# A change to a kernel

A Trainium2 kernel in raw Bass. Each change is traced through the code before it is run; then its result is given, and at the end why.

## The inputs

From the reference program:

~~~python
kernel_name = 'mk_macaron_d2_jaxref_r8_16af80'
~~~

The reference program's inputs, by name, type and shape:

~~~text
L0_attn_x: float32 [4, 1024, 128]
L0_attn_Wqkv: float32 [384, 128]
L0_attn_Wout: float32 [128, 128]
L0_attn_bout: float32 [128]
L0_ffn_router_w: float32 [8, 128]
L0_ffn_expert_bias: float32 [8]
L0_ffn_w1: float32 [8, 256, 128]
L0_ffn_w3: float32 [8, 256, 128]
L0_ffn_w2: float32 [8, 128, 256]
L0_ffn_sw1: float32 [2, 256, 128]
L0_ffn_sw3: float32 [2, 256, 128]
L0_ffn_sw2: float32 [2, 128, 256]
L1_attn_in_proj_weight: float32 [3072, 128]
L1_attn_in_proj_bias: float32 [3072]
L1_attn_out_proj_weight: float32 [128, 1024]
L1_attn_out_proj_bias: float32 [128]
L1_ffn_w_gate: float32 [352, 128]
L1_ffn_w_up: float32 [352, 128]
L1_ffn_w_down: float32 [128, 352]
~~~

## The kernel

This version passes the check below. Parts that the changes do not touch are left out, as marked.

~~~python
import concourse.bass as bass
from concourse import mybir
from contextlib import ExitStack
F32 = mybir.dt.float32
F32R = mybir.dt.float32r
ALU = mybir.AluOpType
ACT = mybir.ActivationFunctionType
AX = mybir.AxisListType
P = 128
D = 128
NT = 32
QT = 4
W = QT * P
# ... lines 14 to 42 left out
    def sb(self, name, shape, dt=F32):
        return self.stack.enter_context(self.nc.sbuf_tensor(f"{self.name}_{name}", shape, dt))
# ... lines 45 to 49 left out
def need(engine, sem, n):
    if not isinstance(n, int) or n > 0:
        engine.wait_ge(sem, n)
# ... lines 53 to 67 left out
        last = nc.vector.bn_aggr(mv[:, 2 * k:2 * k + 2], stats[:, 6 * k:6 * k + 6])
# ... lines 69 to 105 left out
def norm_transposed(nc, C, name, load, natural=False, router=None):
    X, ident, xh, xl = C["X"], C["ident"], C["xh"], C["xl"]
    with Scope(nc, name) as s:
# ... lines 109 to 127 left out
        with nc.Block() as block:
# ... lines 129 to 157 left out
            def _(act):
# ... lines 159 to 162 left out
                def tiles(k):
# ... lines 164 to 172 left out
            def _(pe):
                load.tensor(pe)
                def tiles(k):
# ... lines 176 to 197 left out
    def __init__(self, engine, sem, base=0):
        self.engine, self.sem, self.base, self.n = engine, sem, base, 0
# ... lines 200 to 219 left out
RING = 4
# ... lines 221 to 230 left out
def moe_stage(nc, C, name, Wt, turn, fp4=None):
    X, ident, xh, xl, rank = C["X"], C["ident"], C["xh"], C["xl"], C["rank"]
# ... lines 233 to 243 left out
    with Scope(nc, name) as s:
        XN = s.sb("XN", [P, NT, ROW + 2])
        XO, TAG = (0, 2), (D, 0)
        list_of = lambda j: j // LIST_TILES
        rest, rested = s.sb("rest", [P, NT]), s.sem("rested")
        before, slot_ids = s.sb("before", [P, P]), s.sb("slot_ids", [1, LIST_TILES])
# ... lines 250 to 258 left out
        tiles, cum, base = s.sb("tiles", [P, 8]), s.sb("cum", [P, 8]), s.sb("base", [P, 8])
# ... lines 260 to 289 left out
        xq_loaded = [s.sem(f"xq_loaded{u}") for u in range(RING)]
# ... lines 291 to 308 left out
        with nc.Block() as block:
            @block.sync
            def _(sp):
# ... lines 312 to 335 left out
                for q in range(QUADS):
                    if q == LIST_TILES // QT:
                        sp.wait_ge(sent2, SENT)
                    if q >= RING:
                        sp.wait_ge(y_sent[q % RING], landed(q % RING, q // RING))
                    if q == LIST_TILES // QT + RING:
                        load_back(0)
                    rows_of = xs_dram[q * W:q * W + tiles_of(q) * P, :]
                    sp.dma_start(xq[q % RING][:, 0:tiles_of(q), :], rows_of.rearrange("(j p) c -> p j c", p=P)).then_inc(xq_loaded[q % RING], 16)
# ... lines 345 to 350 left out
            def _(pool):
# ... lines 352 to 373 left out
                for j in range(SLOT_TILES):
                    q = j // QT
                    pool.wait_ge(yq_kept, j + 1)
                    pool.wait_ge(xq_loaded[q % RING], 16 * (q // RING + 1))
                    g_.indirect_dma_start(y_dram, bass.IndirectOffsetOnAxis(xq[q % RING][:, j % QT, TAG[list_of(j)]:TAG[list_of(j)] + 1].bitcast(I32), 0),
                                          yq[q % RING][:, j % QT, :], None).then_inc(y_sent[q % RING], 16)
            @block.tensor
            def _(pe):
                mm = nc.tensor.matmul
                def shared_gate_up(n):
# ... lines 384 to 392 left out
                    for wt, xv, a, b in ((wh, xh, True, False), (wh, xl, False, False), (wl, xh, False, True)):
                        last = mm(up_of(n % 2), wt[:, o + HID:o + HID + P], xv[:, xw], start=a, stop=b)
                    last.then_inc(up_ready, 1)
                def shared_down(n):
# ... lines 397 to 401 left out
                    mm(po[:, :], w2[:, o:o + D], h[n % 2][:, :], start=(i == 0), stop=(i == NCHUNK - 1)).then_inc(h_used, 1)
# ... lines 403 to 409 left out
                for k in range(NW // 2):
# ... lines 411 to 418 left out
                    for u in range(2):
                        w = 2 * k + u
                        pe.wait_ge(copied, w + 1)
                        for j in range(QT):
                            last = mm(pm[:, (w * QT + j) * 8:(w * QT + j) * 8 + 8], xt[u][:, j * P:(j + 1) * P], Wt.rw[:, :], start=True, stop=True)
# ... lines 424 to 429 left out
                for n in range(ND):
# ... lines 431 to 433 left out
                    if n in (0, COUNT2):
# ... lines 435 to 439 left out
                        mm(pm[:, 0:NT * 8], ones[:, :], cv, start=True, stop=True, skip_group_check=True)
                        mm(pm[:, NT * 8:2 * NT * 8], before[:, :], cv, start=True, stop=True, skip_group_check=True).then_inc(summed, 1)
# ... lines 442 to 444 left out
                def turn_rows(q):
                    pe.wait_ge(xq_loaded[q % RING], 16 * (q // RING + 1))
# ... lines 447 to 449 left out
                    for j in range(tiles_of(q)):
                        o = XO[list_of(q * QT + j)]
                        last = nc.tensor.transpose(tp[0][:, j * P:(j + 1) * P], xq[q % RING][:, j, o:o + D], ident[:, :])
                    last.then_inc(q_turned, 1)
                def gate_up(r, es):
# ... lines 455 to 460 left out
                    for u in range(2):
                        c = slice((2 * (r % 2) + u) * P, (2 * (r % 2) + u + 1) * P)
                        for xv, wt, a, b in ((xqh, wh, True, False), (xql, wh, False, False), (xqh, wl, False, True)):
                            last = mm(gu[r % 2][:, u, :], xv[q % 2][:, c], wt[:, bass.ds(es[u] * GU, GU)], start=a, stop=b)
# ... lines 465 to 473 left out
                def down(r, es):
# ... lines 475 to 478 left out
                    for u in range(2):
                        o = u * P
                        for c in range(HC):
                            last = mm(results[r % 2][:, o:o + P], hT[r % 2][:, u, c, :], w2[:, bass.ds(es[u] * (HC * D) + c * D, D)], start=(c == 0), stop=(c == HC - 1), skip_group_check=True)
# ... lines 483 to 500 left out
                if fp4:
# ... lines 502 to 505 left out
                    for bank, i in ((tp[0], 0), (pm, 1)):
                        for c, (a, k) in enumerate(IC):
                            o = (3 * i + c) * P
                            nc.tensor.transpose(bank[:, a:a + k], fw[0:k, o:o + P], ident[0:k, 0:k])
                    for c, (a, k) in enumerate(IC):
# ... lines 511 to 514 left out
            def _(act):
# ... lines 516 to 519 left out
                for w in range(NW):
# ... lines 521 to 525 left out
                    if w == 3:
                        act.wait_ge(sgu_loaded, 16)
                        c = slice(E_ROUTED * GU, E_ALL * GU)
                        a.activation(wh[:, c], raw[:, c], ACT.Copy).then_inc(w_high, 1)
                for n in range(ND):
                    if n == GATES_AT:
                        act.wait_ge(gap_ready, 1)
                        a.activation(ex[:, :], dif[:, :], ACT.Exp).then_inc(exp_ready, 1)
# ... lines 534 to 558 left out
                def keep(j):
# ... lines 560 to 562 left out
                    if j % QT == 0:
                        need(act, y_sent[q % RING], landed(q % RING, q // RING))
                    a.activation(yq[q % RING][:, j % QT, :], results[r % 2][:, (j % 2) * P:(j % 2 + 1) * P], ACT.Copy,
                                 scale=xq[q % RING][:, j % QT, TAG[list_of(j)] + 1:TAG[list_of(j)] + 2]).then_inc(yq_kept, 1)
# ... lines 567 to 578 left out
            def _(dve):
# ... lines 580 to 584 left out
                def normalise(w):
                    for j in range(QT):
                        t = w * QT + j
                        v.tensor_scalar(XN[:, t, 2:2 + D], X[:, t * D:(t + 1) * D], mv[:, 2 * t:2 * t + 1], rstd[:, t:t + 1],
# ... lines 589 to 597 left out
                def add_back(w):
                    dve.wait_ge(y_turned, w + 1)
                    xw = X[:, w * W:(w + 1) * W]
# ... lines 601 to 606 left out
                for w in range(NW):
# ... lines 608 to 610 left out
                    if w == 5:
                        low_weights(slice(E_ROUTED * GU, E_ALL * GU), 1)
                rankv = rank[:, :].unsqueeze(1).to_broadcast([P, NT, 8])
                def largest(src, m, one, k):
                    st.done(v.tensor_reduce(m[:, :], src[:, :, :], AX.X, ALU.max))
                    st.done(v.tensor_tensor(eq[:, :, :], src[:, :, :], wide(m), ALU.is_equal))
                    st.done(v.tensor_tensor(eq[:, :, :], eq[:, :, :], rankv, ALU.mult))
                    st.done(v.tensor_reduce(r1[:, :], eq[:, :, :], AX.X, ALU.max))
                    v.tensor_tensor(one[:, :, :], eq[:, :, :], wide(r1), ALU.is_equal).then_inc(counted, 1)
                    dve.wait_ge(counted, k + 1)
                def order(k, hidden_at):
# ... lines 622 to 626 left out
                    st.done(v.tensor_scalar(tiles[:, :], iv[:, :, NT - 1], 1.0 / P, 0.5 - 0.5 / P, ALU.mult, ALU.add))
                    shared_hidden(hidden_at)
                    st.done(v.tensor_scalar(tiles[:, :], tiles[:, :], ROUND, None, ALU.add))
                    st.done(v.tensor_scalar(tiles[:, :], tiles[:, :], ROUND, float(P), ALU.subtract, ALU.mult))
                    st.done(v.tensor_tensor_scan(cum[:, :], ones[:, 0:8], tiles[:, :], 0.0, ALU.mult, ALU.add))
                    st.count(v.tensor_tensor(base[:, :], cum[:, :], tiles[:, :], ALU.subtract))
                    st.done(v.tensor_tensor(pos[:, :, :], pos[:, :, :], pm[:, NT * 8:2 * NT * 8].rearrange("p (t e) -> p e t", e=8), ALU.add))
                    st.done(v.tensor_tensor(pos[:, :, :], pos[:, :, :], base[:, :].unsqueeze(2).to_broadcast([P, 8, NT]), ALU.add))
                def position(one, p, k):
                    st.done(v.tensor_tensor(one[:, :, :], one[:, :, :], pos[:, :, :].rearrange("p e t -> p t e"), ALU.mult))
                    st.done(v.tensor_reduce(p[:, :], one[:, :, :], AX.X, ALU.add))
                    v.tensor_scalar(dest[:, k, :], p[:, :], float(k * LIST_TILES * P), None, ALU.add).then_inc(dest_ready, 1)
                def owners(k, hidden_at):
                    st.done(v.tensor_tensor(below[:, :, :], cum[0:1, :].unsqueeze(1).to_broadcast([1, LIST_TILES, 8]),
                                            slot_ids[:, :].unsqueeze(2).to_broadcast([1, LIST_TILES, 8]), ALU.is_le))
                    st.done(v.tensor_reduce(owner[:, :], below[:, :, :], AX.X, ALU.add))
# ... lines 643 to 678 left out
                def low(q):
                    dve.wait_ge(q_high, q + 1)
                    c = slice(0, tiles_of(q) * P)
# ... lines 682 to 693 left out
                def quantise_weights(n):
                    dve.wait_ge(f_step, 1 + n)
                    U = mybir.dt.uint32
                    if n == 0:
                        dve.wait_ge(f_loaded, 7 * 16)
                        v.tensor_reduce(fam[:, :], fwb, AX.X, ALU.max, apply_absolute_value=True).then_inc(f_step, 1)
# ... lines 700 to 717 left out
                for r in range(PAIRS):
# ... lines 719 to 725 left out
                    if ADD_FIRST <= r < ADD_FIRST + NT // QT:
                        i = r - ADD_FIRST
                        dve.wait_ge(back[0][i * QT * PARTS // NT], 16)
                        for t in range(i * QT, (i + 1) * QT):
                            c = slice(t * D, (t + 1) * D)
                            v.scalar_tensor_tensor(X[:, c], YB[0][:, c], g1[:, t:t + 1], X[:, c], ALU.mult, ALU.add).then_inc(first_added, 1)
# ... lines 732 to 739 left out
                for part in range(PARTS + 1):
                    if part < PARTS:
                        c = slice(part * NT * D // PARTS, (part + 1) * NT * D // PARTS)
                        dve.wait_ge(back[1][part], 16)
                        v.tensor_tensor(X[:, c], X[:, c], YB[1][:, c], ALU.add).then_inc(added, 1)
# ... lines 745 to 755 left out
    def __init__(self, engine, sem, base, src, y, m, am, sc, rs, used=None):
# ... lines 757 to 761 left out
def fp4_quantize(nc, s):
    v = nc.vector
    U = mybir.dt.uint32
    s.st.done(v.tensor_reduce(s.am, s.src, AX.X, ALU.max, apply_absolute_value=True))
# ... lines 766 to 782 left out
def fp4_stage(nc, C, name, Wt, out=None):
    X, ident = C["X"], C["ident"]
    with Scope(nc, name) as s:
# ... lines 786 to 792 left out
        blocks_of = lambda n: slice(0 if n >= LAG else HB, HB + XB if n < NP2 else HB)
# ... lines 794 to 804 left out
        with nc.Block() as block:
            @block.sync
            def _(sp):
                if out is not None:
                    for k in range(NP2):
                        c = slice(k * TP2 * D, (k + 1) * TP2 * D)
                        sp.wait_ge(x_updated, k + 1)
                        sp.dma_start(out[:, c], X[:, c]).then_inc(stored, 16)
                    sp.wait_ge(stored, 16 * NP2)
            @block.vector
            def _(dve):
# ... lines 816 to 828 left out
                def add_back(k):
                    dve.wait_ge(down_ready, k + 1)
                    xs = X[:, bass.ds(k * TP2 * D, TP2 * D)]
# ... lines 832 to 861 left out
            def _(act):
# ... lines 863 to 866 left out
                def normalise(k, first):
                    if not first:
                        need(act, qstep, QSTEPS * (k - 1) + SRC_READ)
                    for j in range(TP2):
                        t = k * TP2 + j
                        a.activation(xn.rearrange("p n b -> p (n b)")[:, j * D:(j + 1) * D], X[:, bass.ds(t * D, D)],
                                     ACT.Identity, bias=shift[:, bass.ds(t, 1)], scale=rstd[:, bass.ds(t, 1)]).then_inc(xn_ready, 1)
# ... lines 874 to 989 left out
def attention1_stage(nc, C, name, load):
    X, ident, xh, xl, mask16, mask2 = C["X"], C["ident"], C["xh"], C["xl"], C["mask16"], C["mask2"]
# ... lines 992 to 997 left out
    with Scope(nc, name) as s:
# ... lines 999 to 1010 left out
        q_ready, k_ready, q_kept, k_kept, s_ready, masked, reduced = (
            s.sem(x) for x in ("q_ready", "k_ready", "q_kept", "k_kept", "s_ready", "masked", "reduced"))
        v_ready, v_kept, x_copied, expanded, t_ready, t_kept, pv_ready, a_kept, o_done, o_added = (
            s.sem(x) for x in ("v_ready", "v_kept", "x_copied", "expanded", "t_ready", "t_kept", "pv_ready", "a_kept", "o_done", "o_added"))
        zeroed, soft, shifted, exp_done, p_ready, bias_added, wl_ready = (
            s.sem(x) for x in ("zeroed", "soft", "shifted", "exp_done", "p_ready", "bias_added", "wl_ready"))
        def slots(engine, slot):
            def at(w):
                for r in range(8):
                    slot(w, r, (lambda lag: True) if not isinstance(w, int) else (lambda lag, i=8 * w + r: 0 <= i - lag < NU))
# ... lines 1021 to 1026 left out
        with nc.Block() as block:
            @block.tensor
            def _(pe):
                mm = nc.tensor.matmul
                def split3(out, wcols, x_hi, x_lo, stationary_x):
                    for wt, xx, a, b in ((Wt["wh"], x_hi, True, False), (Wt["wh"], x_lo, False, False), (Wt["wl"], x_hi, False, True)):
                        lhs, rhs = (xx, wt[:, wcols]) if stationary_x else (wt[:, wcols], xx)
                        last = mm(out, lhs, rhs, start=a, stop=b)
                    return last
                def slot(w, r, on):
                    i = 8 * w + r
                    if on(L_QK):
# ... lines 1039 to 1043 left out
                        split3(pq[:, :], slice(r * P, (r + 1) * P), xh[:, xs], xl[:, xs], False).then_inc(q_ready, 1)
                        need(pe, k_kept, 2 * j)
                        split3(pk[:, :], slice(INNER1 + r * P, INNER1 + (r + 1) * P), xh[:, xs], xl[:, xs], False).then_inc(k_ready, 1)
# ... lines 1047 to 1054 left out
                    if on(L_V):
# ... lines 1056 to 1063 left out
                        split3(pV[:, :], slice(c0, c0 + 512), xsh[:, gp * P:(gp + 1) * P], xsl[:, gp * P:(gp + 1) * P], True).then_inc(v_ready, 1)
                    if on(L_OUT):
# ... lines 1066 to 1071 left out
                        for c in range(4):
                            last = mm(pO[:, 0:D], ab[:, c * P:(c + 1) * P], Wt["wo"][:, (4 * u + c) * D:(4 * u + c + 1) * D],
                                      start=(u == 0 and c == 0), stop=(u == 1 and c == 3))
                        last.then_inc(o_done, 1)
                    if on(L_S):
# ... lines 1077 to 1080 left out
                        need(pe, masked, j)
                        for gp in range(QT):
                            for g in range(2):
                                o = gp * P + g * 64
                                last = mm(pS[g * 64:(g + 1) * 64, gp * P:(gp + 1) * P].rearrange("p (a k) -> p a k", a=2),
# ... lines 1086 to 1088 left out
                    if on(L_PV):
# ... lines 1090 to 1094 left out
                        for hh in range(8):
                            h0 = (hh % 2) * 64
                            last = mm(pA[h0:h0 + 64, (hh // 2) * P:(hh // 2 + 1) * P], vb[par][:, hh * 64:(hh + 1) * 64],
                                      pt[par][:, hh * P:(hh + 1) * P], start=True, stop=True)
                        last.then_inc(pv_ready, 1)
                slots(pe, slot)
            @block.scalar
            def _(act):
                a = nc.scalar
                def slot(w, r, on):
# ... lines 1105 to 1109 left out
                    if r == 1 and on(2):
                        need(act, shifted, w)
                        a.activation(Ec[:, :, :], Dc[:, :, :], ACT.Exp, scale=DH1 ** -0.5).then_inc(exp_done, 1)
# ... lines 1113 to 1126 left out
                slots(act, slot)
            @block.vector
            def _(dve):
                v = nc.vector
                flat = lambda t: t[:, :, :]
                def slot(w, r, on):
                    i = 8 * w + r
                    if on(L_QK):
                        need(dve, k_ready, i + 1)
                        need(dve, s_ready, i - 1)
                        for par in range(2):
                            o = slice(64 * par, 64 * par + 64)
# ... lines 1139 to 1144 left out
                    if on(L_S):
# ... lines 1146 to 1149 left out
                        v.tensor_tensor(md[:, :, :], pS[:, :].rearrange("p (n b) -> p n b", b=PER),
                                        mask16[:, :].unsqueeze(1).to_broadcast([P, 32, PER]), ALU.mult).then_inc(masked, 1)
                    if on(L_OUT) and (r - L_OUT) % 2 == 1:
# ... lines 1153 to 1156 left out
                        xs = X[:, bass.ds((wt * QT + (r - L_OUT) % 8 // 2) * D, D)]
                        v.tensor_tensor(xs, pO[:, 0:D], xs, ALU.add).then_inc(o_added, 1)
                    if on(L_S):
                        need(dve, masked, j + 1)
                        if rr == 0:
                            need(dve, shifted, w)
                        v.tensor_reduce(Cc[:, :, :].rearrange("p (g h) t -> p g (h t)", g=QT)[:, :, rr * 8:rr * 8 + 8],
                                        md[:, :, :].rearrange("p (g m) b -> p g m b", g=QT), AX.X, ALU.add).then_inc(reduced, 1)
                    if r == 0 and on(1):
# ... lines 1166 to 1168 left out
                        st.done(v.tensor_reduce(mx[:, :], Cc[:, :, :], AX.X, ALU.max))
                        if not isinstance(w, int) or w > 1:
                            need(dve, exp_done, w - 1)
                        v.tensor_tensor(Dc[:, :, :], Cc[:, :, :], b(mx), ALU.subtract).then_inc(shifted, 1)
                    if r == 1 and on(2):
                        b = lambda t: t[:, :].unsqueeze(2).to_broadcast([P, QT * HEADS1, SEQ1])
                        st = Steps(dve, soft, 3 * (w - 1) + 1)
                        need(dve, exp_done, w)
                        st.done(v.tensor_reduce(sm[:, :], Ec[:, :, :], AX.X, ALU.add))
# ... lines 1178 to 1184 left out
                slots(dve, slot)
            @block.gpsimd
            def _(pool):
                g = nc.gpsimd
                LE = L_TURN - 1
                def slot(w, r, on):
# ... lines 1191 to 1207 left out
                for u in range(2):
                    c = slice(2 * INNER1 + u * 512, 2 * INNER1 + (u + 1) * 512)
                    g.tensor_tensor(Wt["wl"][:, c], Wt["raw"][:, c], Wt["wh"][:, c].bitcast(F32), ALU.subtract).then_inc(wl_ready, 1)
                xs = X[:, :].rearrange("p (t f) -> p t f", f=D)
                g.tensor_tensor(xs, xs, Wt["bo"][:, :].unsqueeze(1).to_broadcast([P, NT, D]), ALU.add).then_inc(bias_added, 1)
                slots(pool, slot)
HEADS0, DH0 = 16, 8
SEQ0, BATCH0 = 1024, 4
G0 = HEADS0 // 4
KT = SEQ0 // P
# ... lines 1218 to 1222 left out
def attention0_stage(nc, C, name, Wt):
    X, ident, identb, xh, xl = C["X"], C["ident"], C["identb"], C["xh"], C["xl"]
    after_query, identr, rows, headmask = C["after_query"], C["identr"], C["rows"], C["headmask"]
    NG = G0 * BATCH0
    d, wh, wl = C["dram"], Wt.wh, Wt.wl
    with Scope(nc, name) as s:
        V = s.sb("V", [P, NT, HEADS0, DH0 + 1])
        aT = s.sb("aT", [P, NT * P])
        oT, rec, at = s.sb("oT", [P, 512]), s.sb("rec", [P, 16]), s.sb("at", [P, KT, D])
        mv, std, rstd, tmp = oT[:, 0:2 * NT], oT[:, 2 * NT:3 * NT], oT[:, 3 * NT:4 * NT], oT[:, 4 * NT:6 * NT]
        RING = 3
        Q = [s.sb(f"Q{u}", [P, SEQ0], F32R) for u in range(2)]
        QK = [s.sb(f"QK{u}", [P, SEQ0], F32R) for u in range(RING)]
        KM = [s.sb(f"KM{u}", [P, 4, SEQ0], F32R) for u in range(2)]
# ... lines 1237 to 1243 stand in the diff
        pX, pO = [s.ps(f"pX{u}", [P, 512]) for u in range(2)], s.ps("pO", [P, 512])
        raw, bo = Pr[2][:, :, :].rearrange("p h c -> p (h c)")[:, 0:Wt.n], Pr[3][:, 0, 0:D]
        wo = Pr[0][:, 0, 0:D]
        xn, tp, pv = [Pr[u][:, 0, :] for u in range(2)], [pE[u][:, :] for u in range(2)], pE[0][:, :]
        loaded, wo_loaded, w_high, w_low, ones_set, biased = (s.sem(x) for x in ("loaded", "wo_loaded", "w_high", "w_low", "ones_set", "biased"))
# ... lines 1249 to 1257 left out
            s.sem(x) for x in ("ready", "proj_done", "high_done", "split_done", "k0_masked", "k1_masked", "k_first", "q0_masked", "q1_masked", "zeroed"))
        k_masked, q_masked = (k0_masked, k1_masked), (q0_masked, q1_masked)
        sm_ready, maxed, mstep, m_wide, m_turned, m_kept, filled = (
            s.sem(x) for x in ("sm_ready", "maxed", "mstep", "m_wide", "m_turned", "m_kept", "filled"))
# ... lines 1262 to 1277 stand in the diff
        LATE, AT_MAX = 2, 13
        BANK = (0, 1, 1, 1)
        with nc.Block() as block:
            @block.sync
            def _(sp):
                sp.dma_start(raw, d["qkv_w"]).then_inc(loaded, 16)
                sp.dma_start(bo, d["bout"].to_broadcast([P, D])).then_inc(bo_loaded, 16)
                def spread_keys(G, c, done):
                    for h in range(4):
                        r = slice(32 * h, 32 * h + 32)
                        sp.dma_start(KM[G % 2][r, h, c].bitcast(F32), QK[G % RING][r, c].bitcast(F32)).then_inc(done, 16)
                def spread_queries(G, half):
                    need(sp, m_kept, 2 * G + half + 1)
                    need(sp, st_ready, NE * (G - 1) + (NE if half else NE0))
                    for h in range(4):
                        r = slice(32 * h, 32 * h + 32)
                        sp.dma_start(QM[half][r, h, :].bitcast(F32), Q[G % 2][r, half * 512:half * 512 + 512].bitcast(F32)).then_inc(q_masked[half], 16)
                sp.wait_ge(zeroed, 1)
                sp.wait_ge(km_zeroed, 1)
                for half in range(2):
                    sp.wait_ge(split_done, 1 + 2 * half)
                    spread_keys(0, slice(half * 512, half * 512 + 512), k_first if half else k_masked[0])
# ... lines 1300 to 1303 left out
                spread_keys(1, slice(0, SEQ0), k_masked[1])
                sp.wait_ge(zeroed, 4)
                for G in range(NG):
                    spread_queries(G, 1)
                    if G + 2 < NG:
                        sp.wait_ge(split_done, 4 * (G + 2) + 2)
                        sp.wait_ge(sm_ready, NM * (G + 1))
                        spread_keys(G + 2, slice(0, SEQ0), k_masked[G % 2])
                    if G + 1 < NG:
                        spread_queries(G + 1, 0)
                sp.wait_ge(pv_done, NJ * (NG - 1) + NJ - 3)
                sp.dma_start(wo, d["wout"]).then_inc(wo_loaded, 16)
            @block.tensor
            def _(pe):
                mm = nc.tensor.matmul
                def project(G, i):
                    sv, g = G // 4, G % 4
                    c = (1 - i // 2) * G0 * P + g * P
                    xs = slice(sv * SEQ0 + (i % 2) * 512, sv * SEQ0 + (i % 2) * 512 + 512)
                    for w, xx, a, b in ((wh, xh, True, False), (wh, xl, False, False), (wl, xh, False, True)):
                        last = mm(pX[BANK[i]][:, :], w[:, c:c + P], xx[:, xs], start=a, stop=b)
# ... lines 1325 to 1331 left out
                def project_values(w):
                    need(pe, xl_ready, w + 1)
                    need(pe, v_kept, w)
                    for sv in range(BATCH0):
                        c = slice(sv * SEQ0 + w * P, sv * SEQ0 + (w + 1) * P)
                        for xx, ww, a, b in ((xh, wh, True, False), (xl, wh, False, False), (xh, wl, False, True)):
# ... lines 1338 to 1344 stand in the diff
                    elif n == 0:
# ... lines 1346 to 1356 stand in the diff
                    need(pe, m_wide, 2 * (2 * G + half + 1))
                    c = slice(half * 512, half * 512 + 512)
                    mm(pX[0][:, :], identr[:, :], Q[G % 2][:, c], start=True, stop=False, skip_group_check=True)
                    for j in range(4):
                        last = mm(pX[0][:, j * P:(j + 1) * P], mw[:, 4 * half + j, :, :].rearrange("p h c -> p (h c)"), identr[:, :],
# ... lines 1362 to 1378 stand in the diff
                        need(pe, selected, 8 * G + (kt + 1))
                    if kt == 0:
                        need(pe, o_kept, 2 * G + half)
                    for h in range(4):
                        last = mm(pO[32 * h:32 * h + DH0 + 1, lo:512], V[:, (G // 4) * KT + kt, 4 * (G % 4) + h, :],
                                  Pr[j % 4][:, h, lo:512], start=(kt == 0), stop=(kt == 4 * half + 3))
                    last.then_inc(pv_done, 1)
# ... lines 1386 to 1391 left out
                    need(pe, o_normed, 8 * (sv + 1))
                    for j in range(4):
                        last = nc.tensor.transpose(pX[half][:, j * P:(j + 1) * P], at[:, half * 4 + j, :], ident[:, :])
                    last.then_inc(fin_turned, 1)
                def main(G):
# ... lines 1397 to 1402 stand in the diff
                        if e == AT_O1 and G > 0:
                            need(pe, split_done, min(4 * (G + 2), 4 * NG))
                            turn_output(G - 1, 1)
                        if e in AT_FIN and first:
                            need(pe, m_kept, 2 * G + 2)
                            turn_batch(G // 4 - 1, AT_FIN.index(e))
                        if e in AT_K and further:
                            i = AT_K.index(e)
                            if first:
# ... lines 1412 to 1414 left out
                        if e == AT_O0:
                            need(pe, *((split_done, 4 * (G + 2) + 1) if further else (m_kept, 2 * G + 2)))
                            turn_output(G, 0)
                        if e in AT_Q and further:
                            i = AT_Q.index(e)
                            need(pe, split_done, 4 * (G + 2) + 2 + i)
                            project(G + 2, 2 + i)
# ... lines 1422 to 1429 stand in the diff
                            if AT_V[j] - NE == e and G > 0:
                                values(G - 1, j)
                keep_busy(nc, C, pM[1][:, :], 14)
                for w in range(NW):
                    turn_rows(w)
                    keep_busy(nc, C, pM[1][:, :], 2)
# ... lines 1436 to 1443 left out
                for n in range(NM):
                    max_unit(0, n)
# ... lines 1446 to 1450 left out
                    if n == NM0 + 1:
# ... lines 1452 to 1461 left out
                for j in range(NJ):
                    if AT_V[j] >= NE:
# ... lines 1464 to 1471 left out
                for w in range(NW):
                    need(pe, y_added, w - 1)
                    for j in range(QT):
                        t = w * QT + j
                        last = mm(pM[w % 2][:, j * P:(j + 1) * P], aT[:, t * P:(t + 1) * P], wo, start=True, stop=True)
                    last.then_inc(y_ready, 1)
            @block.scalar
            def _(act):
# ... lines 1480 to 1484 left out
                def keep_maximum(G, half):
                    need(act, m_turned, 2 * G + half + 1)
                    a.activation(Q[G % 2][:, half * 512:half * 512 + 512], pX[0][:, :], ACT.Copy).then_inc(m_kept, 1)
                def keep_output(G, half):
                    need(act, pv_done, NJ * G + (NJ if half else 4))
# ... lines 1490 to 1492 left out
                    need(act, fin_turned, 2 * sv + half + 1)
                    a.activation(aT[:, :].rearrange("p (n s b) -> p s n b", s=BATCH0, b=PER)[:, sv:sv + 1, half * 32:half * 32 + 32, :],
                                 pX[half][:, :].rearrange("p (a n b) -> p a n b", a=1, b=PER), ACT.Copy).then_inc(fin_kept, 1)
                def fill_mask(G, n):
                    act.wait_ge(maxed, NM * G + n - 2)
                    a.activation(pM[n % 3][:, :], after_query[:, :], ACT.Copy).then_inc(filled, 1)
                def main(G):
                    more, further, first = G + 1 < NG, G + 2 < NG, G % 4 == 0 and G > 0
# ... lines 1501 to 1512 stand in the diff
                            fill_mask(G + 2, 0)
                        if e == AT_M1:
                            keep_maximum(G, 1)
                        if e == AT_TAKE[1] and G > 0:
                            keep_output(G - 1, 1)
                        if e in AT_K and further:
                            keep_high(G + 2, AT_K.index(e), AT_K.index(e))
                        if e == AT_TAKE[0]:
                            keep_output(G, 0)
                        if e in AT_FIN and first:
                            keep_batch(G // 4 - 1, AT_FIN.index(e))
                        if e in AT_Q and further:
                            keep_high(G + 2, 2 + AT_Q.index(e), 2 + AT_Q.index(e))
                        if e == AT_M0 and more:
# ... lines 1527 to 1530 left out
                def keep_values(w):
                    act.wait_ge(v_ready, w + 1)
                    act.wait_ge(ones_set, 1)
                    a.activation(V[:, :, :, :].rearrange("p (s k) h c -> p s k h c", k=KT)[:, :, w, :, 0:DH0],
                                 pv.rearrange("p (s h c) -> p s h c", s=BATCH0, c=DH0), ACT.Copy).then_inc(v_kept, 1)
# ... lines 1536 to 1538 left out
                a.activation(KM[0][:, 2:4, :], ident[:, 0:1].unsqueeze(2).to_broadcast([P, 2, SEQ0]), ACT.Copy, scale=0.0).then_inc(km_zeroed, 1)
# ... lines 1540 to 1563 left out
            def _(dve):
                v = nc.vector
                def split(G, i, k):
                    need(dve, high_done, 4 * G + k + 1)
                    dst = Q[G % 2] if i // 2 else QK[G % RING]
                    if i // 2:
                        need(dve, st_ready, NE * (G - 2) + (NE0 if i % 2 else 0) + 1 if G >= 2 else 0)
                    else:
                        need(dve, st_ready, NE * (G - RING + 1))
# ... lines 1573 to 1584 stand in the diff
                    v.tensor_reduce(m[:, t, :], parts[:, t, :, :].rearrange("p t k h -> p t h k"), AX.X, ALU.max).then_inc(mstep, 1)
                    need(dve, mstep, 2 * G + half + 1)
                    need(dve, m_turned, 2 * (G - 1) + half + 1)
                    v.tensor_copy(mw[:, t, :, 24], m[:, t, :]).then_inc(m_wide, 1)
                    need(dve, m_wide, 2 * (2 * G + half) + 1)
                    v.tensor_tensor(mw[:, t, :, 25], m[:, t, :], mw[:, t, :, 24].bitcast(F32), ALU.subtract).then_inc(m_wide, 1)
                def output(G, half):
# ... lines 1592 to 1595 left out
                    v.reciprocal(r, o[:, :, :, DH0]).then_inc(rec_done, 1)
# ... lines 1597 to 1600 left out
                    v.tensor_tensor(at[:, 4 * half:4 * half + 4, c:c + 32].rearrange("p q (h d) -> p q h d", h=4), o[:, :, :, 0:DH0],
                                    r.unsqueeze(3).to_broadcast([P, 4, 4, DH0]), ALU.mult).then_inc(o_normed, 1)
                def main(G):
                    more, further = G + 1 < NG, G + 2 < NG
                    for n in range(NM + 1):
                        if n == AT_MAX and more:
# ... lines 1607 to 1609 left out
                        for i in range(2):
                            if n == AT_K[i] + LATE and further:
# ... lines 1612 to 1614 left out
                        for i in range(2):
                            if n == AT_Q[i] + LATE and further:
                                split(G + 2, 2 + i, 2 + i)
                        if n < NM and more:
                            max_unit(G + 1, n)
                    if more:
# ... lines 1621 to 1623 left out
                def normalise(w):
                    need(dve, xt_in_psum, w - 1)
                    for j in range(QT):
                        t = w * QT + j
                        v.tensor_scalar(xn[w % 2][:, j * P:(j + 1) * P], X[:, t * D:(t + 1) * D], mv[:, 2 * t:2 * t + 1], rstd[:, t:t + 1],
# ... lines 1629 to 1645 left out
                for n in range(NM):
                    if n == NM0:
# ... lines 1648 to 1652 left out
                    max_unit(0, n)
# ... lines 1654 to 1658 left out
                for w in range(NW + 1):
                    if w < NW:
                        need(dve, y_ready, w + 1)
                        xs = X[:, w * W:(w + 1) * W]
                        v.tensor_tensor(xs, pM[w % 2][:, :], xs, ALU.add).then_inc(y_added, 1)
                    if w:
                        need(dve, y_added, w)
                        for t in range((w - 1) * QT, w * QT):
                            measure(nc, C, t)
            @block.gpsimd
# ... lines 1669 to 1675 stand in the diff
                pool.wait_ge(xn_ready, NT)
                g_.memset(parts[:, :, :, :], -BIG).then_inc(ready, 1)
                g_.memset(V[:, :, :, DH0:DH0 + 1], 1.0).then_inc(ones_set, 1)
                g_.memset(mw[:, :, :, :].bitcast(F32), 0.0).then_inc(ready, 1)
                for buf in (QM[0], KM[1], QM[1]):
                    g_.memset(buf[:, :, :].bitcast(F32), 0.0).then_inc(zeroed, 1)
                xt = X[:, :].rearrange("p (t f) -> p t f", f=D)
# ... lines 1683 to 1690 left out
def build(nc, d, out):
    with Scope(nc, "k") as s:
        BF16 = mybir.dt.bfloat16
        X = s.sb("X", [P, NT * D])
        C = dict(X=X, stats=s.sb("stats", [P, NT * 6]), ident=s.sb("ident", [P, P]), rank=s.sb("rank", [P, E_ROUTED]),
# ... lines 1696 to 1700 left out
        C["y_sent"] = [s.sem(f"y_sent{u}") for u in range(RING)]
        C["y_dram"] = nc.dram_tensor("slot_results", [2 * TOKENS + SLOTS, D], F32).ap()
        with Scope(nc, "c") as t:
# ... lines 1704 to 1707 left out
            with nc.Block() as block:
                @block.sync
                def _(sp):
                    for part in range(XPARTS):
                        c = slice(part * NT * D // XPARTS, (part + 1) * NT * D // XPARTS)
                        sp.dma_start(X[:, c], d["x"][:, c]).then_inc(x_loaded[part], 16)
# ... lines 1714 to 1742 left out
def kernel(**inputs):
# ... lines 1744 to 1754 left out
    rows = np.stack([0 * r, -1.0 * ((r == 24) | (r == 25)), -1.0 * (r // DH0 == 1), 1.0 * ((r == 24) | (r == 25)) - 1.0 * (r // DH0 == 2)], 1).astype(np.float32)
# ... lines 1756 to 1759 left out
    after = np.where(p[None] > p[:, None], NEG, 0.0).astype(np.float32)
    w0 = a["L0_attn_Wqkv"].T
    qk = np.zeros((D, 2, HEADS0, 4, DH0), np.float32)
    qk[:, :, :, 0:3, :] = w0[:, 0:2 * D].reshape(D, 2, HEADS0, 1, DH0)
# ... lines 1764 to 1789 left out
~~~

## The check

Each version is built for the chip and then run in the instruction-level simulator with its race detector on. The run must end, and the outputs must be finite and agree with the reference within bounds. A version can fail by a data race, a semaphore race, a deadlock, NaN or inf, wrong values, a read of memory that it has not written, or a refusal by the build. The simulator fills memory that was never written with NaN and refuses most reads of bytes that still belong to an earlier tile. The race detector takes semaphore waits and drains, with what follows from them, as order. Queue order serves between TensorE's matmuls and transposes, except in the row-tile case below; on another engine it does not order a compute instruction's write after an earlier compute instruction's read, whatever the distance. It also counts as data races, when nothing orders them, two engines on one PSUM bank and 32-partition quadrant, reads included; two matmuls from different row tiles of one tiling mode into one bank and quadrant; and two Pool instructions in which different Q7 cores both read or both write the same 16 partitions, the cores being counted from each operand's start partition. A wait on an engine's compute instruction covers its earlier compute instructions. Most reads of SBUF or PSUM bytes last written under another tensor's name are refused, padding included.

## Change 1, to the kernel above

~~~diff
--- before.py
+++ after.py
@@ -1237,7 +1237,8 @@
         QM = [s.sb(f"QM{u}", [P, 4, SEQ0 // 2], F32R) for u in range(2)]
         high = s.sb("high", [P, 512], F32R)
         Pr = [s.sb(f"Pr{u}", [P, 4, 512]) for u in range(4)]
-        parts, m = s.sb("parts", [P, KT, KT, 4]), s.sb("m", [P, KT, 4])
+        ON_DIAGONAL, SINGLE, PAIR, NSLOT = 0, 1, 2, 5
+        parts, m = s.sb("parts", [P, KT, NSLOT, 4]), s.sb("m", [P, KT, 4])
         mw = s.sb("mw", [P, KT, 4, 32], F32R)
         pE = [s.ps(f"pE{u}", [P, 512]) for u in range(2)]
         pM = [s.ps(f"pM{u}", [P, 512]) for u in range(3)]
@@ -1262,16 +1263,26 @@
         st_ready, exp_done, selected, pv_done = (s.sem(x) for x in ("st_ready", "exp_done", "selected", "pv_done"))
         o_kept, o_turned, rec_done, o_normed, fin_turned, fin_kept, y_ready, y_added = (
             s.sem(x) for x in ("o_kept", "o_turned", "rec_done", "o_normed", "fin_turned", "fin_kept", "y_ready", "y_added"))
-        MU = [(qt, kb) for qt in range(KT) for kb in range(qt + 1)]
-        NM, NM0 = len(MU), 10
-        DIAG = [n for n in range(NM) if MU[n][0] == MU[n][1]]
-        NJ, EU = 12, []
-        for j in range(NJ):
-            half, kt = (0, j) if j < 4 else (1, j - 4)
-            EU += [(j, half, kt, q) for q in range(max(0, kt - 4 * half), 4)]
-        NE, NE0 = len(EU), sum(1 for u in EU if u[1] == 0)
-        FIRST_OF = [min(e for e in range(NE) if EU[e][0] == j) for j in range(NJ)]
-        LAST_OF = [max(e for e in range(NE) if EU[e][0] == j) for j in range(NJ)]
+        heads_of = lambda pair: slice(2 * pair, 2 * pair + 2)
+        rows_of = lambda pair: slice(64 * pair, 64 * pair + 64)
+        pair_of_keys = lambda qt, i: (((qt, 2 * i, 2),), PAIR + i)
+        diagonals = lambda qt: (((qt, qt, 1), (qt + 1, qt + 1, 1)), ON_DIAGONAL)
+        singles = lambda qt: (((qt, qt - 1, 1), (qt + 2, qt + 1, 1)), SINGLE)
+        MU0 = [pair_of_keys(2, 0), diagonals(0), pair_of_keys(3, 0), diagonals(2), singles(1)]
+        MU1 = [pair_of_keys(4, 0), pair_of_keys(4, 1), diagonals(4), pair_of_keys(5, 0), pair_of_keys(5, 1), pair_of_keys(6, 0), pair_of_keys(6, 1),
+               diagonals(6), pair_of_keys(6, 2), pair_of_keys(7, 0), pair_of_keys(7, 1), pair_of_keys(7, 2), singles(5)]
+        MU = [(pair, tiles, slot) for tiles, slot in MU0 + MU1 for pair in (1, 0)]
+        NM, NM0 = len(MU), 2 * len(MU0)
+        DIAG = [n for n in range(NM) if MU[n][2] == ON_DIAGONAL]
+        NJ = 12
+        EU0 = [((0, 0, 0, 2),), ((0, 0, 2, 2),), ((1, 1, 2, 2),), ((1, 1, 1, 1), (3, 3, 3, 1)), ((2, 2, 2, 2),)]
+        EU1 = [((4 + kt, kt, q, 2),) for kt in range(5) for q in (0, 2)] + [((9, 5, 2, 2),), ((9, 5, 1, 1), (11, 7, 3, 1)), ((10, 6, 2, 2),)]
+        EU = [(half, pair, tiles) for half, units in ((0, EU0), (1, EU1)) for tiles in units for pair in (0, 1)]
+        NE, NE0 = len(EU), 2 * len(EU0)
+        units_of = lambda j: [e for e in range(NE) if any(tile[0] == j for tile in EU[e][2])]
+        FIRST_OF, LAST_OF = [min(units_of(j)) for j in range(NJ)], [max(units_of(j)) for j in range(NJ)]
+        KEY_TILE = [j if j < 4 else j - 4 for j in range(NJ)]
+        CROSS = [max(e for e in units_of(j) for i, kt, q, nq in EU[e][2] if i == j and q <= kt - 4 * EU[e][0] < q + nq) if j < 4 or j >= 8 else None for j in range(NJ)]
         AT_V = (8, 12, 13, 14, 19, 25, 31, 33, 35, 37, 39, 42)
         AT_TAKE = (14, 6)
         AT_M1, AT_O1, AT_FIN, AT_K, AT_O0, AT_Q, AT_M0 = 4, 10, (13, 14), (16, 18), 21, (23, 29), 27
@@ -1338,7 +1349,8 @@
                             last = mm(pv[:, sv * P:(sv + 1) * P], xx[:, c], ww[:, 2 * G0 * P:], start=a, stop=b)
                     last.then_inc(v_ready, 1)
                 def max_unit(G, n):
-                    qt, kb = MU[n]
+                    pair, tiles, slot = MU[n]
+                    hs, r = heads_of(pair), rows_of(pair)
                     if G == 0 and n in (0, NM0):
                         need(pe, split_done, 4 if n else 2)
                         pe.wait_ge(k_first if n else k_masked[0], 64)
@@ -1346,11 +1358,13 @@
                         need(pe, split_done, 4 * (G + 1))
                         need(pe, k_masked[G % 2], 64 * (G // 2 + 1))
                     need(pe, maxed, NM * G + n - 2)
-                    if G and kb == qt:
+                    masked = slot == ON_DIAGONAL
+                    if G and masked:
                         pe.wait_ge(filled, len(DIAG) * (G - 1) + DIAG.index(n) + 1)
-                    last = mm(pM[n % 3][:, :].rearrange("p (h k) -> p h k", h=4), Q[G % 2][:, qt * P:(qt + 1) * P],
-                              KM[G % 2][:, :, kb * P:(kb + 1) * P], start=(G == 0 or kb < qt), stop=(G > 0 or kb < qt), skip_group_check=True)
-                    if G == 0 and kb == qt:
+                    for i, (qt, kb, nk) in enumerate(tiles):
+                        last = mm(pM[n % 3][:, i * 256:i * 256 + 2 * nk * P].rearrange("p (h k) -> p h k", h=2), Q[G % 2][r, qt * P:(qt + 1) * P],
+                                  KM[G % 2][r, hs, kb * P:(kb + nk) * P], start=(i == 0 and not (G and masked)), stop=(i == len(tiles) - 1), skip_group_check=True)
+                    if G == 0 and masked:
                         last = mm(pM[n % 3][:, :], identb[:, :], after_query[:, :], start=False, stop=True, skip_group_check=True)
                     last.then_inc(sm_ready, 1)
                 def turn_maximum(G, half):
@@ -1362,17 +1376,20 @@
                                   start=False, stop=(j == 3), skip_group_check=True)
                     last.then_inc(m_turned, 1)
                 def exp_unit(G, e):
-                    j, half, kt, q = EU[e]
+                    half, pair, tiles = EU[e]
+                    hs, r = heads_of(pair), rows_of(pair)
                     if e in (0, NE0):
                         need(pe, q_masked[half], 64 * (G + 1))
                     if G == 0 and e < 2:
                         need(pe, xl_ready, NW)
                         need(pe, v_kept, NW)
                     need(pe, exp_done, NE * G + e - 1)
-                    mm(pE[e % 2][:, :].rearrange("p (h c) -> p h c", h=4), QK[G % RING][:, kt * P:(kt + 1) * P],
-                       QM[half][:, :, q * P:(q + 1) * P], start=True, stop=True, skip_group_check=True).then_inc(st_ready, 1)
+                    for i, (j, kt, q, nq) in enumerate(tiles):
+                        last = mm(pE[e % 2][:, i * 256:i * 256 + 2 * nq * P].rearrange("p (h c) -> p h c", h=2), QK[G % RING][r, kt * P:(kt + 1) * P],
+                                  QM[half][r, hs, q * P:(q + nq) * P], start=(i == 0), stop=(i == len(tiles) - 1), skip_group_check=True)
+                    last.then_inc(st_ready, 1)
                 def values(G, j):
-                    half, kt = EU[FIRST_OF[j]][1:3]
+                    half, kt = min(j // 4, 1), KEY_TILE[j]
                     lo = max(0, kt - 4 * half) * P
                     need(pe, exp_done, NE * G + LAST_OF[j] + 1)
                     if kt >= 4 * half:
@@ -1397,6 +1414,8 @@
                     more, further, first = G + 1 < NG, G + 2 < NG, G % 4 == 0 and G > 0
                     for e in range(NE):
                         exp_unit(G, e)
+                        if more:
+                            max_unit(G + 1, e)
                         if e == AT_M1:
                             need(pe, m_kept, 2 * G + 1)
                             turn_maximum(G, 1)
@@ -1422,8 +1441,6 @@
                         if e == AT_M0 and more:
                             need(pe, o_normed, 2 * G + 1)
                             turn_maximum(G + 1, 0)
-                        if more:
-                            max_unit(G + 1, e)
                         for j in range(NJ):
                             if AT_V[j] == e:
                                 values(G, j)
@@ -1501,12 +1518,14 @@
                     if G == 0:
                         fill_mask(1, 0)
                     for e in range(NE):
-                        j, half, kt, q = EU[e]
+                        half, pair, tiles = EU[e]
                         need(act, st_ready, NE * G + e + 1)
-                        if e == FIRST_OF[j]:
-                            need(act, pv_done, NJ * G + j - 3)
-                        a.activation(Pr[j % 4][:, :, q * P:(q + 1) * P], pE[e % 2][:, :].rearrange("p (h c) -> p h c", h=4),
-                                     ACT.Exp, scale=DH0 ** -0.5).then_inc(exp_done, 1)
+                        for i, (j, kt, q, nq) in enumerate(tiles):
+                            if e == FIRST_OF[j]:
+                                need(act, pv_done, NJ * G + j - 3)
+                            last = a.activation(Pr[j % 4][:, heads_of(pair), q * P:(q + nq) * P],
+                                                pE[e % 2][:, i * 256:i * 256 + 2 * nq * P].rearrange("p (h c) -> p h c", h=2), ACT.Exp, scale=DH0 ** -0.5)
+                        last.then_inc(exp_done, 1)
                         if more and e + 2 in DIAG:
                             fill_mask(G + 1, e + 2)
                         if further and e + 2 == NM:
@@ -1573,12 +1592,14 @@
                     v.scalar_tensor_tensor(dst[:, (i % 2) * 512:(i % 2) * 512 + 512], high[:, :].bitcast(F32),
                                            rows[:, 3 - i // 2:4 - i // 2], pX[BANK[i]][:, :], ALU.mult, ALU.add).then_inc(split_done, 1)
                 def max_unit(G, n):
-                    qt, kb = MU[n]
+                    pair, tiles, slot = MU[n]
                     need(dve, sm_ready, NM * G + n + 1)
                     if n in (0, NM0):
                         need(dve, mstep, 2 * G - 1 if n == 0 else 2 * G)
-                    v.tensor_reduce(parts[:, qt, kb, :], pM[n % 3][:, :].rearrange("p (h k) -> p h k", h=4),
-                                    AX.X, ALU.max).then_inc(maxed, 1)
+                    first, last = tiles[0][0], tiles[-1][0]
+                    into, of = parts[:, first:last + 1:max(1, last - first), slot, heads_of(pair)], pM[n % 3][:, :]
+                    of = of.rearrange("p (t h k) -> p t h k", t=len(tiles), h=2)
+                    v.tensor_reduce(into, of, AX.X, ALU.max).then_inc(maxed, 1)
                 def maximum(G, half):
                     t = slice(4 * half, 4 * half + 4)
                     need(dve, maxed, NM * G + (NM if half else NM0))
@@ -1669,7 +1690,7 @@
             def _(pool):
                 g_ = nc.gpsimd
                 def select(G, j, c):
-                    need(pool, exp_done, NE * G + FIRST_OF[j] + 1)
+                    need(pool, exp_done, NE * G + CROSS[j] + 1)
                     blk = Pr[j % 4][:, :, c * P:(c + 1) * P]
                     g_.affine_select(blk, blk, [[0, 4], [1, P]], ALU.is_ge, 0.0, base=0, channel_multiplier=-1).then_inc(selected, 1)
                 g_.memset(KM[0][:, 0:2, :].bitcast(F32), 0.0).then_inc(zeroed, 1)
~~~

### Trace

**Step 1. The diff, hunk by hunk.**
- Allocation: `parts` shrinks from [P, 8, 8, 4] to [P, 8, 5, 4], with slot constants.
- Tables: new `MU`, `NM0`, `DIAG`, `EU`, `FIRST_OF`, `LAST_OF`, `CROSS`. Max units and exp units now each cover two heads and 64 rows.
- PE `max_unit`: one or two matmuls per unit into `pM[n % 3]`, with new start/stop flags and `masked`.
- PE `exp_unit`: one or two matmuls into `pE[e % 2]`. `values` takes `half, kt` from formulas.
- PE `main`: `max_unit(G + 1, e)` moves to directly after `exp_unit(G, e)`.
- ACT `main`: the exp is cut per tile, with one `exp_done` per unit.
- DVE `max_unit`: a strided write into `parts`. Pool `select` waits on `CROSS[j]`.

**Step 2. Do the counts hold?** `MU0` has 5 entries and `MU1` has 13, each doubled, so NM = 36 and NM0 = 10. `EU0` has 5 and `EU1` has 10 + 3, each doubled, so NE = 36 and NE0 = 10. The loop `for e in range(NE)` calling `max_unit(G + 1, e)` therefore still covers every max unit.

**Step 3. Are all key tiles covered?** Query tile 1 gets its diagonal and (1,0). Tile 3 gets 0-1, its diagonal and (3,2). Tile 5 gets 0-3, its diagonal and (5,4). Tile 7 gets 0-5, its diagonal and (7,6). The largest slot is PAIR + 2 = 4 < 5. Slots not used keep the `-BIG` memset. In the DVE write, `singles(1)` gives `1:4:2`, which is tiles 1 and 3; `diagonals(0)` gives `0:2:1`. Shapes are [P, t, 2] from [P, t, 2, k], as they should be.

**Step 4. Does a 64-row contraction lose terms?** `KM` and `QM` hold head h only in rows 32h to 32h+31, by the spread DMAs, and zero elsewhere. Heads 2·pair and 2·pair+1 lie in rows 64·pair to 64·pair+63, so nothing is lost.

**Step 5. Do different row tiles meet in one bank?** Consecutive units alternate between rows 64-127 and rows 0-63. Unit n reuses the bank of n−3 only after `need(pe, maxed, NM * G + n - 2)`, and DVE's increment for n−3 follows its wait on `sm_ready`. Exp unit e reuses the bank of e−2 after `exp_done` ≥ NE·G+e−1. Within a unit all tiles share one pair. For G = 0 the `identb` matmul uses 128 rows, another mode. Both reuses are ordered.

**Step 6. Are the written-bits right?** In an unmasked two-tile unit, i = 0 starts and clears the bank's bits. Then i = 1 with start False overwrites columns 256-511 and sets their bits, so all 512 columns end set. A later masked unit with start False adds onto the data that ACT wrote, which is the stated behaviour of the bits in the Trainium skill's "PSUM — Partial Sum Buffer". This holds only if the fill has finished.

**Step 7. Which units are filled, and which are waited for?** Two-entry expansion puts `diagonals` at table entries 1, 3, 7 and 12:
- entry 1 of `MU0` gives n = 2, 3;
- entry 3 of `MU0` gives n = 6, 7;
- entry 2 of `MU1` gives n = 14, 15;
- entry 7 of `MU1` gives n = 24, 25.

So DIAG = [2, 3, 6, 7, 14, 15, 24, 25]. Unit 0 is now `pair_of_keys(2, 0)`, which is not masked. In the old table n = 0 was (0, 0), a diagonal.

ACT still has `if G == 0: fill_mask(1, 0)`, and at the end `if further and e + 2 == NM:` with `fill_mask(G + 2, 0)`. Besides these, `if more and e + 2 in DIAG` now fills all 8 diagonal units. Each group therefore raises `filled` 9 times, while PE counts `len(DIAG) * (G - 1) + DIAG.index(n) + 1`, 8 per group.

**Step 8. Is the stray fill of `pM[0]` ordered with PE's unit 0 of group 1?** ACT in `main(0)` waits `maxed` ≥ 36 + 0 − 2 = 34, then writes all of `pM[0]`. PE in `main(0)` issues `exp_unit(0, 0)` and then `max_unit(1, 0)`, whose waits are `split_done` ≥ 8, `k_masked[1]` ≥ 64 and `maxed` ≥ 34. `masked` is False, so `filled` is not waited on. The matmul writes `pM[0]`.

Could an earlier wait cover the fill? `exp_unit(0, 0)` asks for `exp_done` ≥ −1, which is none. The first exp that follows the fill on ACT raises `exp_done` to 1, and PE asks for that only at `exp_unit(0, 2)`, after `max_unit(1, 0)` and `max_unit(1, 1)`. The group 1 splits rest on `high_done` for group 1; `main(0)` on ACT only calls `keep_high(G + 2, ...)`, so they do not follow the fill.

Could ACT instead be after PE? Its wait of 34 is met by group 0 units up to 33. PE's unit is number 36 and DVE's read of it would be `maxed` 37. Neither direction is ordered. Two engines write the same bank and quadrants, which the same PSUM page calls a collision.

**Step 9. What of the true diagonal units?** For G = 1, n = 2 PE waits `filled` ≥ 1. That is already met by the stray fill. The real `fill_mask(1, 2)` comes after exp 0 on ACT and raises it to 2. PE at e = 2 has waited only `exp_done` ≥ 1, which precedes that fill. So `pM[2]` is open to the same conflict, and every later group is one further count ahead. An early `filled` also risks lost masks and wrong values.

**Step 10. Does a deadlock come before it?** `filled` only runs ahead, so it cannot starve PE. The tightest ring slot is j = 11: FIRST_OF is 32 and ACT needs `pv_done` ≥ 12G + 8, meaning values j = 7, issued at AT_V = 33. PE reaches e = 33 with `exp_done` ≥ 36G + 32, units up to 31, so it issues `values(G, 7)` before needing exp 32. For j = 3, FIRST_OF is 6 and `values(G-1, 11)` is issued at 42 − 36 = 6; PE's `exp_unit(G, 8)` comes later. Neither closes a cycle.

**Step 11. Remaining places.** `CROSS` takes the later unit, pair 1, that writes the diagonal block, so `select` follows both halves. `values` waits for `LAST_OF`. The row starts 0 and 64 are legal row-tile positions. Nothing here suggests a refusal by the build or an unwritten read.

**Step 12. Forecast.** Group 0 max units should run clean. At the first steps of `main(0)`, ACT's leftover `fill_mask(1, 0)` and PE's now unmasked `max_unit(1, 0)` both write `pM[0]` with nothing between them, on every schedule. Wrong values from early masks would be a later consequence. A data race on the PSUM bank is expected to be reported first.

Verdict before the run: it fails with a data race (chance of passing: 4 in 100).

### Result

The version failed with a data race.

~~~text
PsumBankConflict: PSUM bank conflict (core 0): PE WRITE(z_pM0) and the earlier Activation WRITE(z_pM0) both use PSUM bank 2, partitions 0-31, and nothing orders them: the earlier instruction is Activation instruction #231 and engine PE is only synchronized with Activation instructions through #230.
Prior Instruction I-11135 : ACT Activation wait:S[z_maxed]>=34 out=[dt.float32@z_pM0_set:[[512, 128], [1, 512]]] in=[dt.bfloat16@k_after_query_set:[[512, 128], [1, 512]], 0, 1, 0] func=ActivationFunctionType.Copy  update:S[z_filled]++1
Current Instruction I-6563 :  PE Matmult wait:S[z_maxed]>=34 out=[dt.float32@z_pM0_set:[[512, 128], [1, 512]]] in=[dt.float32r@z_KM1_set+264192:[[4096, 64], [1024, 2], [1, 256]], dt.float32r@z_Q1_set+65792:[[1024, 64], [1, 128]]] start_tensor_calc=True stop_tensor_calc=True tile_size=(64, 128) tile_position=(64, 0)  update:S[z_sm_ready]++1
~~~

## Trying a fix

Step 8 found this: Activation #231 is the leftover `fill_mask(1, 0)`, and the PE matmul is `max_unit(1, 0)`, both waiting `z_maxed` >= 34 on `pM0`. Unit 0 needs no mask, so both unit-0 fills must go, leaving the eight that `DIAG` counts.

~~~diff
--- before.py
+++ after.py
@@ -1516,6 +1516,4 @@
                 def main(G):
                     more, further, first = G + 1 < NG, G + 2 < NG, G % 4 == 0 and G > 0
-                    if G == 0:
-                        fill_mask(1, 0)
                     for e in range(NE):
                         half, pair, tiles = EU[e]
@@ -1529,6 +1527,4 @@
                         if more and e + 2 in DIAG:
                             fill_mask(G + 1, e + 2)
-                        if further and e + 2 == NM:
-                            fill_mask(G + 2, 0)
                         if e == AT_M1:
                             keep_maximum(G, 1)
~~~

Every remaining fill has a unit that waits for it: eight per group, in `DIAG` order, matching PE's `filled` counts from 1 upward. The smallest entry, 2, is filled at e = 0, so none is missed. Each fill waits only for unit e - 1, issued earlier on PE, so no cycle appears. The remaining risk is a hidden fault in the new row tiles, the `parts` writes or the left-out lines. Chance of passing: 82 in 100.

The patched version passed the check.

The pass confirms that no access to `pM[0]` is left unordered, and the hidden faults that the forecast feared did not show; the patched version was not run on a chip. The patch cures the fault: it deletes the stray writers, adds no wait and gives up no part of the change. The two deletions were run together, so neither is proven alone. No other printed place needs the same repair.

## Why change 1 failed

The deciding rule comes from the check: two engines on one PSUM bank and quadrant need an order between them. Before the change, unit 0 was (0, 0), a diagonal. The leftover fills were its real masks, and `pe.wait_ge(filled, ...)` ordered them.

The Trainium skill's "PSUM — Partial Sum Buffer" calls simultaneous access a hardware error in which colliding writes can be dropped. Results on a chip could be wrong: a collision if the two overlap, or lost scores if the fill lands after the matmul. Not run.

The trace in hindsight. The forecast was right, and step 8 decided it. Its remark on the group 1 splits leans on left-out lines, and the message settles that doubt. Recounted and sound: NM = NE = 36, NM0 = NE0 = 10, the eight `DIAG` units, and FIRST_OF 32 against `AT_V` 33 for j = 11. Step 7's nine increments hold for groups 1 to 15. Step 9's second fault, `filled` ≥ 1 met by the stray fill before `fill_mask(1, 2)`, is real by the code but was not shown by a run; the patched version lacks it, since its first increment is the fill of unit 2. The pass of the patched version also fits steps 3 to 6, 10 and 11.

To carry over. When a table of work units is reordered, look for calls that name a unit by a literal index, such as `fill_mask(1, 0)`. Check that the unit still has the property that made the other engine wait, and that each wait's count can still be reached only after the increment that it is meant for.
